# A change to a kernel

A Trainium2 kernel in raw Bass. Each change is traced through the code before it is run; then its result is given, and at the end why.

## The inputs

The reference program's inputs, by name, type and shape:

~~~text
x: float32 [8, 128, 128]
cond_1024: float32 [8, 128]
ctx_768: float32 [8, 128, 96]
L0_xcond_ln1_w: float32 [128]
L0_xcond_ln1_b: float32 [128]
L0_xcond_g1_w: float32 [128, 128]
L0_xcond_g1_b: float32 [128]
L0_xcond_b1_w: float32 [128, 128]
L0_xcond_b1_b: float32 [128]
L0_xcond_ln2_w: float32 [128]
L0_xcond_ln2_b: float32 [128]
L0_xcond_g2_w: float32 [128, 128]
L0_xcond_g2_b: float32 [128]
L0_xcond_b2_w: float32 [128, 128]
L0_xcond_b2_b: float32 [128]
L0_xcond_sa_wq: float32 [128, 1024]
L0_xcond_sa_wkv: float32 [128, 2048]
L0_xcond_sa_wo: float32 [1024, 128]
L0_xcond_sa_bo: float32 [128]
L0_xcond_ca_lnc_w: float32 [96]
L0_xcond_ca_lnc_b: float32 [96]
L0_xcond_ca_wq: float32 [128, 1024]
L0_xcond_ca_wkv: float32 [96, 2048]
L0_xcond_ca_wo: float32 [1024, 128]
L0_xcond_ca_bo: float32 [128]
L0_xcond_ff_w1: float32 [128, 512]
L0_xcond_ff_b1: float32 [512]
L0_xcond_ff_w2: float32 [512, 128]
L0_xcond_ff_b2: float32 [128]
L1_xcond_W_ada: float32 [128, 768]
L1_xcond_b_ada: float32 [768]
L1_xcond_W_qkv: float32 [128, 384]
L1_xcond_b_qkv: float32 [384]
L1_xcond_W_proj: float32 [128, 128]
L1_xcond_b_proj: float32 [128]
L1_xcond_W_ctx: float32 [96, 128]
L1_xcond_b_ctx: float32 [128]
L1_xcond_W_q: float32 [128, 128]
L1_xcond_W_k: float32 [128, 128]
L1_xcond_W_v: float32 [128, 128]
L1_xcond_W_out: float32 [128, 128]
L1_xcond_b_out: float32 [128]
L1_xcond_W_fc1: float32 [128, 512]
L1_xcond_b_fc1: float32 [512]
L1_xcond_W_fc2: float32 [512, 128]
L1_xcond_b_fc2: float32 [128]
~~~

## The kernel

This version passes the check below. Parts that the changes do not touch are left out, as marked.

~~~python
from contextlib import ExitStack
import numpy as np
import concourse.bass as bass
from concourse import mybir
F32 = mybir.dt.float32
BF16 = mybir.dt.bfloat16
ALU = mybir.AluOpType
ACT = mybir.ActivationFunctionType
AX = mybir.AxisListType
P = 128
B = 8
HALF = B // 2
BANK = HALF * P
DC = 96
H = 16
DH0 = 64
DH1 = 8
FF = 4
RUN = H // 2
RUNS = 4
ITEMS = RUNS * RUN
GROUPS = 4
SLOTS = H // GROUPS
GR = P // GROUPS
VW = 32
EPS0, EPS1 = 1e-5, 1e-6
VECS = ["g1_b", "b1_b", "g2_b", "b2_b", "ada1", "ada0", "ada3", "ada2", "ada5", "ada4", "ln1_w", "ln1_b", "ln2_w", "ln2_b",
        "lnc_w", "lnc_b", "b_q", "b_k", "b_v", "b_ctx"] + [f"ffb{c}" for c in range(FF)] + [f"fcb{c}" for c in range(FF)]
COL = {name: i for i, name in enumerate(VECS)}
ROWS = {name: i for i, name in enumerate(["sa_bo", "ca_bo", "ff_b2", "b_proj", "b_out", "b_fc2"])}
SQ = {name: i for i, name in enumerate(["q", "k", "v", "proj", "cq", "ck", "cv", "out", "ctx"])}
IDENT = 0
MASK = P
COND = MASK + SLOTS
VEC = COND + B
NFIRST = VEC + len(VECS)
COS = [NFIRST, NFIRST + P]
SIN = [NFIRST + 2 * P, NFIRST + 3 * P]
NSMALL = NFIRST + 4 * P
NMOD = 10
MOD_STAGES = [(0, 2), (2, NMOD)]
MODS = [0, 0, 2, 4, 6, 8]
SPLIT_XN = [[1, 2, 3, 4, 5], [1, 2, 3, 4]]
SPLIT_H = [[0, 1, 2, 3], [0, 1, 2, 3, 5]]
def place(s):
    return s // (2 * RUN), s // RUN % 2, s % RUN
def copied_by_act(s):
    return s < RUN or s % RUN in (0, 2, 4)
def swaps(m):
    return (m + 1) // 2
def build(nc, small_in, x_in, ctx_in, ctxT_in, wqkv_in, wswap_in, wmod_in, wsq_in, wff_in, row_in, out):
    es = ExitStack()
    with es:
        def sb(name, shape, dt=F32):
            return es.enter_context(nc.sbuf_tensor(name, shape, dt))
        def sem(name):
            return es.enter_context(nc.semaphore(name))
        def pair(name):
            return [sem(f"{name}{i}") for i in range(2)]
# ... lines 60 to 111 left out
        bank = [es.enter_context(nc.psum_tensor(f"bank{i}", [P, BANK], F32)) for i in range(8)]
        S, T, X, Y, O, W = bank[0:2], bank[2:4], bank[4], bank[5], bank[6], bank[7]
        SB = [S[0], S[1], X]
# ... lines 115 to 119 left out
        def vcol(name, n=P):
            return small[0:n, VEC + COL[name]:VEC + COL[name] + 1]
        def four(ap):
            return ap.rearrange("p (u t) -> p u t", u=HALF)
        def bcols(u):
            return slice(u * P, (u + 1) * P)
        def batches(half):
            return slice(HALF * half, HALF * (half + 1))
        def score_bank(s, hh):
            return SB[(2 * s + hh) % 3] if s < RUN else SB4[2 * (s % 2) + hh]
        def value_slots(half, hh):
            lanes = vst[:, half, :].rearrange("p (n w) -> p n w", w=2 * VW)
            return lanes[:, :, 48 * hh:48 * hh + DH1]
# ... lines 133 to 159 left out
        PROJ = [("ctx1", 0), ("ctx1", 1), ("ck", 0), ("ck", 1), ("cv", 0), ("cv", 1), ("q", 0), ("k", 0),
                ("q", 1), ("k", 1), ("cq", 0), ("cq", 1)]
        PROJ_BANK = [O, O, O, O, O, O, X, Y, Y, W, S[1], S[1]]
        AT = {what: i for i, what in enumerate(PROJ)}
        PROJ_SLOT = {9: 0, 10: 1, 17: 2, 18: 3, 25: 4, 26: 5}
        MLPS = {(0, 0): 0, (0, 1): 1, (1, 0): 2, (1, 1): 3}
# ... lines 166 to 168 left out
            def load_x(half):
                sp.dma_start(x[:, batches(half), :], x_in[batches(half), :, :].rearrange("b t d -> t b d")).then_inc(
                    ld_x[half], 16)
            def swap(m):
                for f in range(2):
                    sp.wait_ge(raw_out[f], m)
                    if m >= 2:
                        sp.wait_ge(roped[f], m - 1)
                    for e in range(2):
                        sp.dma_start(swp[e:P:2, m % 2, f, :], raw[1 - e:P:2, m % 2, f, :]).then_inc(swapped[f][m % 2], 16)
            def load(dst, src, done):
                sp.dma_start(dst, src).then_inc(done, 16)
# ... lines 181 to 212 left out
            def store(first, end):
                sp.dma_start(out[first:end, :, :].rearrange("b t d -> t b d"), x[:, first:end, :]).then_inc(stored, 16)
# ... lines 215 to 222 left out
            def inv_std(half, k):
                pool.wait_ge(ln_mv[half], k + 1)
                nc.gpsimd.tensor_tensor(rstd[:, half, :], vare[:, half, :], neg_half[:, 0:HALF], ALU.pow).then_inc(
                    ln_rstd[half], 1)
            def normalise_first(half, k):
                pool.wait_ge(ln_rstd[half], k + 1)
                for u in range(2):
                    last = nc.gpsimd.tensor_scalar(xn[:, HALF * half + u, :], x[:, HALF * half + u, :], mv[:, half, u, 0:1],
                                                   rstd[:, half, u:u + 1], ALU.subtract, ALU.mult)
                last.then_inc(ln_xn[half], 1)
            def context_inv_std(half):
                pool.wait_ge(ctx_mv, half + 1)
                nc.gpsimd.tensor_tensor(rstd_c[:, batches(half)], vare_c[:, batches(half)], neg_half[:, 0:HALF],
                                        ALU.pow).then_inc(ctx_rstd, 1)
            def clear_values(c0, c1):
                pool.memset(vst[:, :, :].rearrange("p a c -> p (a c)")[:, c0 * BANK:c1 * BANK], 0.0).then_inc(padded, 1)
            def ones_among_values():
                pool.wait_ge(padded, 3)
                lanes = vst[:, :, :].rearrange("p a (n w) -> p (a n) w", w=2 * VW)
                pool.memset(lanes[:, :, DH1:DH1 + 49:48], 1.0).then_inc(padded, 1)
            def rope_sine(m, f):
                pool.wait_ge(swapped[f][m % 2], 32 * swaps(m))
                nc.gpsimd.tensor_tensor(four(swp[:, m % 2, f, :]), four(swp[:, m % 2, f, :]), sin[f], ALU.mult).then_inc(
                    rope_sin[f], 1)
            def split_rows():
                pool.wait_ge(ld_rows, 16)
                src, done = rows, 0
                for j in range(3):
                    nc.gpsimd.tensor_copy(parts[:, j, :], src[:, :]).then_inc(row_part, 1)
                    done += 1
                    pool.wait_ge(row_part, done)
                    if j < 2:
                        nc.gpsimd.tensor_tensor(rest[:, :], src[:, :], parts[:, j, :], ALU.subtract).then_inc(row_part, 1)
                        done += 1
                        pool.wait_ge(row_part, done)
                        src = rest
            def mask_keys(a, half, j):
                pool.wait_ge(proj_out, AT["ck" if a else "k", half] + 1)
                if a:
                    for hh in range(2):
                        pool.wait_ge(scores1[hh], RUN * half + 2 * j + 2)
                ins = nc.gpsimd.tensor_scalar(km[:, half, j, :], k1[:, a, half, :], small[:, MASK + j:MASK + j + 1], None,
                                              ALU.mult)
                ins.then_inc(km_rest[half] if j else km_first[half], 1)
            def stage_values(half):
                pool.wait_ge(pv1, RUN * half + RUN)
                src = cv[:, half, :].rearrange("p (n h d) -> p n h d", h=2, d=DH1)
                for hh in range(2):
                    ins = nc.gpsimd.tensor_copy(value_slots(half, hh), src[:, :, hh, :])
                ins.then_inc(vst_out[half], 1)
            def l0_slot(s):
                if 0 <= s < ITEMS - 2:
                    pool.wait_ge(scores[0], s + 1)
                if 1 <= s + 1 < ITEMS - 1:
                    rope_sine(s + 1, 0)
                    rope_sine(s + 1, 1)
                background0(s)
# ... lines 280 to 325 left out
        def _(act):
            def load(dst, src, done):
                act.dma_start(dst, src).then_inc(done, 16)
            def load_wqkv(n):
                load(wqkv[:, n, :], wqkv_in[:, n, :], ld_wqkv[n])
            def load_table(i, func):
                nc.scalar.activation(primer[:, i:i + 1], small[:, 0:1], func)
            def scale_shift(k, half, src, first=0, end=HALF):
                act.wait_ge(ln_T[half], k + 1)
                if src is O:
                    act.wait_ge(ln_h_dve[half], SPLIT_H[half].index(k) + 1)
                act.wait_ge(mod_done, 1 if k < 2 else 2)
                j = MODS[k]
                for u in range(first, 2 if k in SPLIT_H[half] else end):
                    b = HALF * half + u
                    last = nc.scalar.activation(hT[:, half, bcols(u)], src[:, bcols(u)], ACT.Identity,
                                                bias=mod[:, j + 1, b:b + 1], scale=mod[:, j, b:b + 1])
                if end == HALF:
                    last.then_inc(ln_h[half], 1)
            def evacuate_raw(m, f):
                act.wait_ge(filled[f], m + 1)
                if m >= 3:
                    act.wait_ge(swapped[f][m % 2], 32 * swaps(m - 2))
                nc.scalar.activation(raw[:, m % 2, f, :], (X, Y)[f][:, :], ACT.Copy).then_inc(raw_out[f], 1)
            def evacuate_v(m):
                act.wait_ge(filled_v, m + 1)
                nc.scalar.activation(v0[:, m % 4, :], T[1][:, :], ACT.Copy).then_inc(v_out, 1)
            def exp0(s, hh):
                act.wait_ge(rowmax[hh], s + 1)
                for u in range(HALF):
                    last = nc.scalar.activation(prob[:, hh, bcols(u)], S[hh][:, bcols(u)], ACT.Exp,
                                                bias=nmax[:, s % 2, hh, u:u + 1], accum_out=zsum[:, s % 2, hh, u:u + 1])
                last.then_inc(exps[hh], 1)
            def copy_T0(s):
                act.wait_ge(probs_T[1], s + 1)
                nc.scalar.activation(probT[:, s % 2, 1, :], T[1][:, :], ACT.Copy).then_inc(copied[1], 1)
            def evacuate_o(s):
                act.wait_ge(pv, s + 1)
                nc.scalar.activation(oT[:, s % 2, :], O[:, :], ACT.Copy).then_inc(o_out, 1)
# ... lines 365 to 381 left out
            def evacuate_values(half):
                act.wait_ge(proj_v, half + 1)
                act.wait_ge(padded, 4)
                src = (T[1], Y)[half][:, :].rearrange("p (n h d) -> p n h d", h=2, d=DH1)
                for hh in range(2):
                    ins = nc.scalar.activation(value_slots(half, hh), src[:, :, hh, :], ACT.Copy)
                ins.then_inc(vst_out[half], 1)
            def context_scale_shift(half):
                act.wait_ge(ctx_T, half + 1)
                nc.scalar.activation(ctxnT[:, half, :], O[0:DC, :], ACT.Identity, bias=vcol("lnc_b", DC),
                                     scale=vcol("lnc_w", DC)).then_inc(ctx_h, 1)
            def gelu(layer, half, c, src):
                j = FF * MLPS[layer, half] + c
                act.wait_ge(up_done, j + 1)
                nc.scalar.activation(gT[:, c, :], src[:, :], ACT.Gelu_apprx_tanh if layer else ACT.Gelu,
                                     bias=vcol(f"{'fcb' if layer else 'ffb'}{c}")).then_inc(gelu_done, 1)
# ... lines 398 to 424 left out
            def background0(s):
                if s == 4:
                    scale_shift(0, 1, O)
                if s in (6, 8):
                    context_scale_shift(s // 2 - 3)
                if s in PROJ_SLOT:
                    evacuate_proj(*PROJ[PROJ_SLOT[s]])
                if s in (13, 21):
                    scale_shift(1, s // RUN - 1, O)
                if s == 30:
                    scale_shift(3, 0, X)
            def exp1(s, hh):
                act.wait_ge(rowmax1[hh], s + 1)
                for u in range(HALF):
                    last = nc.scalar.activation(prob1[:, s % 2, hh, bcols(u)], score_bank(s, hh)[:, bcols(u)], ACT.Exp,
                                                bias=nmax[:, s % 2, hh, u:u + 1])
                last.then_inc(exps1[hh], 1)
            def copy_T1(s):
                act.wait_ge(probs_T1[1], s + 1)
                nc.scalar.activation(probT1[:, s % 2, 1, :], T[1][:, :], ACT.Copy).then_inc(copied1[1], 1)
            def evacuate_o1(g):
                act.wait_ge(pv1, 4 * g + 4)
                nc.scalar.activation(oS[:, :], O[:, :], ACT.Copy).then_inc(os_out, 1)
            def evacuate_last_o1(first, end):
                act.wait_ge(pv1, ITEMS - 4 + end)
                act.wait_ge(back, 7)
                nc.scalar.activation(oS[:, first * P:end * P], O[:, first * P:end * P], ACT.Copy).then_inc(os_out, 1)
            def evacuate_attention(run):
                act.wait_ge(att_T, run + 1)
                if run < 2:
                    ins = nc.scalar.activation(oT[:, run % 2, :], Y[:, :], ACT.Identity, bias=vcol("b_v"))
                else:
                    ins = nc.scalar.activation(oT[:, run % 2, :], Y[:, :], ACT.Copy)
                ins.then_inc(att_out, 1)
            def l1_slot(s):
# ... lines 460 to 476 left out
                if s == 5:
                    exp1(s, 1)
                if 1 <= s <= ITEMS and copied_by_act(s):
                    copy_T1(s - 1)
                if s % 4 == 1 and 5 <= s <= ITEMS + 1:
                    evacuate_o1(s // 4 - 1)
                if s == 6:
                    scale_shift(3, 1, Y)
                if s < ITEMS and s != 5:
                    exp1(s, 1)
                background1(s)
            def background1(s):
                for run in range(3):
                    if s == RUN * run + 11:
                        evacuate_attention(run)
                if s == 3:
                    scale_shift(2, 1, Y)
                if s == 4:
                    load_table(2, ACT.Gelu)
                    for c in range(FF):
                        gelu(0, 1, c, (Y, W, S[1], T[1])[c])
                    load_table(3, ACT.Exp)
            def last_items():
                scale_shift(5, 0, Y, 0, 2)
                exp1(ITEMS - 1, 0)
                exp1(ITEMS - 1, 1)
                scale_shift(5, 0, Y, 2, HALF)
                evacuate_last_o1(0, 3)
                load_table(4, ACT.Gelu_apprx_tanh)
                evacuate_last_o1(3, 4)
                gelu(1, 0, 0, S[1])
                gelu(1, 0, 1, W)
                evacuate_attention(3)
                gelu(1, 0, 2, X)
                gelu(1, 0, 3, S[0])
                scale_shift(5, 1, Y)
                for c in range(FF):
                    gelu(1, 1, c, (S[0], S[1], X, T[0])[c])
# ... lines 515 to 531 left out
        def _(dve):
            links = [0]
            def link(ins):
                links[0] += 1
                ins.then_inc(dve_link, 1)
                dve.wait_ge(dve_link, links[0])
            def residual(r, half, src, done, count):
                xs = x[:, batches(half), :]
                dve.wait_ge(done, count)
                nc.vector.tensor_tensor(xs, xs, four(src[:, :]), ALU.add).then_inc(x_sum[half], 1)
                dve.wait_ge(x_sum[half], r + 1)
            def ln_stats(k, half):
                for u in range(HALF):
                    last = nc.vector.bn_stats(st[:, half, u, :], x[:, HALF * half + u, :])
                link(last)
            def ln_aggregate(k, half):
                for u in range(HALF):
                    last = nc.vector.bn_aggr(mv[:, half, u, :], st[:, half, u, :])
                link(last)
                nc.vector.tensor_scalar(vare[:, half, :], mv[:, half, :, 1], EPS0 if k < 3 else EPS1, None,
                                        ALU.add).then_inc(ln_mv[half], 1)
            def ln_normalise(k, half, first=0, end=HALF):
                split = k in SPLIT_XN[half]
                dve.wait_ge(ln_rstd[half], k + 1)
                for u in range(2 if split else first, end):
                    last = nc.vector.tensor_scalar(xn[:, HALF * half + u, :], x[:, HALF * half + u, :], mv[:, half, u, 0:1],
                                                   rstd[:, half, u:u + 1], ALU.subtract, ALU.mult)
                if end == HALF:
                    last.then_inc(ln_xn_dve[half] if split else ln_xn[half], 1)
            def scale_shift_last(k, half, src):
                dve.wait_ge(ln_T[half], k + 1)
                j = MODS[k]
                for u in range(2, HALF):
                    b = HALF * half + u
                    last = nc.vector.tensor_scalar(hT[:, half, bcols(u)], src[:, bcols(u)], mod[:, j, b:b + 1],
                                                   mod[:, j + 1, b:b + 1], ALU.mult, ALU.add)
                last.then_inc(ln_h_dve[half], 1)
            def context_stats(half):
                if half == 0:
                    dve.wait_ge(ld_ctx, 16)
                for b in range(HALF * half, HALF * (half + 1)):
                    last = nc.vector.bn_stats(st_c[:, b, :], ctx[:, b, :])
                link(last)
            def context_aggregate(half):
                for b in range(HALF * half, HALF * (half + 1)):
                    last = nc.vector.bn_aggr(mv_c[:, b, :], st_c[:, b, :])
                link(last)
                nc.vector.tensor_scalar(vare_c[:, batches(half)], mv_c[:, batches(half), 1], EPS0, None, ALU.add).then_inc(
                    ctx_mv, 1)
            def context_normalise(half, first):
                dve.wait_ge(ctx_rstd, half + 1)
                for b in range(HALF * half + first, HALF * half + first + 2):
                    last = nc.vector.tensor_scalar(ctx[:, b, :], ctx[:, b, :], mv_c[:, b, 0:1], rstd_c[:, b:b + 1],
                                                   ALU.subtract, ALU.mult)
                if first:
                    last.then_inc(ctx_n, 1)
            def silu_condition():
                dve.wait_ge(exp_c, 1)
                link(nc.vector.tensor_scalar(silu[:, 1, :], silu[:, 0, :], 1.0, None, ALU.add))
                link(nc.vector.reciprocal(silu[:, 2, :], silu[:, 1, :]))
                nc.vector.tensor_tensor(silu[:, 3, :], silu[:, 2, :], condT, ALU.mult).then_inc(silu_done, 1)
            def modulation(stage, src):
                (j0, j1), ln = MOD_STAGES[stage], ("ln1", "ln2")[stage]
                dve.wait_ge(mod_ps, stage + 1)
                bias = small[:, VEC + j0:VEC + j1].unsqueeze(2).broadcast_to([P, j1 - j0, B])
                products = src[:, 0:(j1 - j0) * B].rearrange("p (j b) -> p j b", b=B)
                nc.vector.tensor_tensor(mod[:, j0:j1, :], products, bias, ALU.add).then_inc(mod_read, 1)
                dve.wait_ge(mod_read, stage + 1)
                link(nc.vector.tensor_scalar(mod[:, j0:j1:2, :], mod[:, j0:j1:2, :], 1.0, None, ALU.add))
                link(nc.vector.scalar_tensor_tensor(mod[:, j0 + 1, :], mod[:, j0, :], vcol(f"{ln}_b"), mod[:, j0 + 1, :],
                                                    ALU.mult, ALU.add))
                nc.vector.tensor_scalar(mod[:, j0, :], mod[:, j0, :], vcol(f"{ln}_w"), None, ALU.mult).then_inc(mod_done, 1)
            def row_max(s, hh):
                dve.wait_ge(scores[hh], s + 1)
                nc.vector.tensor_reduce(nmax[:, s % 2, hh, :], four(S[hh][:, :]), AX.X, ALU.max, negate=True).then_inc(
                    rowmax[hh], 1)
            def normalise(s, hh):
                dve.wait_ge(exps[hh], s + 1)
                nc.vector.reciprocal(rz[:, s % 2, hh, :], zsum[:, s % 2, hh, :]).then_inc(recips[hh], 1)
                dve.wait_ge(recips[hh], s + 1)
                nc.vector.tensor_tensor(four(prob[:, hh, :]), four(prob[:, hh, :]),
                                        rz[:, s % 2, hh, :].unsqueeze(2).broadcast_to([P, HALF, P]), ALU.mult).then_inc(
                    norms[hh], 1)
            def copy_T0(s):
                dve.wait_ge(probs_T[0], s + 1)
                nc.vector.tensor_copy(probT[:, s % 2, 0, :], T[0][:, :]).then_inc(copied[0], 1)
            def rope_cosine(m, f):
                if m:
                    dve.wait_ge(raw_out[f], m)
                else:
                    dve.wait_ge(filled[f], 1)
                nc.vector.tensor_tensor(four(qk[:, m % 2, f, :]), four((X, Y)[f][:, :]), cos[f], ALU.mult).then_inc(
                    rope_cos[f], 1)
            def rope_sum(m, f):
                if m:
                    dve.wait_ge(rope_sin[f], m)
                else:
                    dve.wait_ge(first_sin[f], 1)
                dve.wait_ge(rope_cos[f], m + 1)
                nc.vector.tensor_tensor(qk[:, m % 2, f, :], qk[:, m % 2, f, :], swp[:, m % 2, f, :], ALU.add).then_inc(
                    roped[f], 1)
            def first_rope(f):
                dve.wait_ge(first_swap[f], 1)
                nc.vector.tensor_tensor(four(swp[:, 0, f, :]), four(S[f][:, :]), sin[f], ALU.mult).then_inc(first_sin[f], 1)
                rope_cosine(0, f)
                rope_sum(0, f)
            def l0_slot(s):
                if s >= 1 and s != 30:
                    normalise(s - 1, 1)
                row_max(s, 0)
# ... lines 642 to 659 left out
            def middle0(s):
                if s == 27:
                    ln_aggregate(2, 0)
            def shift0(s):
                if s == 4:
                    scale_shift_last(0, 1, O)
                if s in (13, 21):
                    scale_shift_last(1, s // RUN - 1, O)
                if s == 28:
                    scale_shift_last(2, 0, O)
# ... lines 670 to 704 left out
            def mask_first_keys(half):
                dve.wait_ge(proj_out, AT["k", half] + 1)
                nc.vector.tensor_scalar(km[:, half, 0, :], k1[:, 0, half, :], small[:, MASK:MASK + 1], None,
                                        ALU.mult).then_inc(km_first[half], 1)
            def row_max1(s, hh):
                dve.wait_ge(scores1[hh], s + 1)
                nc.vector.tensor_reduce(nmax[:, s % 2, hh, :], four(score_bank(s, hh)[:, :]), AX.X, ALU.max,
                                        negate=True).then_inc(rowmax1[hh], 1)
            def copy_T1(s, hh):
                dve.wait_ge(probs_T1[hh], s + 1)
                nc.vector.tensor_copy(probT1[:, s % 2, hh, :], T[hh][:, :]).then_inc(copied1[hh], 1)
# ... lines 716 to 764 left out
            def background1(s):
                for run in range(3):
                    e = RUN * run
                    if run and s == e + 8:
                        divide(2 * run)
                    if s == e + 10:
# ... lines 771 to 778 left out
            def last_items():
                row_max1(ITEMS - 1, 0)
                row_max1(ITEMS - 1, 1)
                for s in (ITEMS - 2, ITEMS - 1):
                    copy_T1(s, 0)
                    copy_T1(s, 1)
                divide(6)
                dve.wait_ge(o_norm, 7)
                divide(7)
                residual(4, 1, W, acc_done[1], 3)
                ln_stats(5, 1)
                ln_aggregate(5, 1)
                ln_normalise(5, 1)
                scale_shift_last(5, 1, W)
                residual(5, 0, T[1], acc_done[0], 4)
                for i in range(2):
                    dve.wait_ge(acc_done[1], 4 + i)
                    xs = x[:, HALF + 2 * i:HALF + 2 * i + 2, :]
                    nc.vector.tensor_tensor(xs, xs, four((W, Y)[i][:, :])[:, 2 * i:2 * i + 2, :], ALU.add).then_inc(x_sum[1], 1)
# ... lines 798 to 822 left out
        def _(pe):
            def mm(o, lhsT, rhs, start, stop):
                return nc.tensor.matmul(o, lhsT, rhs, start=start, stop=stop, skip_group_check=True)
            def keep_warm(count, dst):
                for _ in range(count):
                    mm(dst[:, :], idle[:, 0:P], idle[:, :], True, True)
            def transpose_norm(k, half, dst):
                pe.wait_ge(ln_xn[half], k + 1)
                if k in SPLIT_XN[half]:
                    pe.wait_ge(ln_xn_dve[half], SPLIT_XN[half].index(k) + 1)
                for u in range(HALF):
                    last = nc.tensor.transpose(dst[u // 2][:, bcols(u)], xn[:, HALF * half + u, :], ident)
                last.then_inc(ln_T[half], 1)
            def wait_hT(k, half):
                pe.wait_ge(ln_h[half], k + 1)
                if k in SPLIT_H[half]:
                    pe.wait_ge(ln_h_dve[half], SPLIT_H[half].index(k) + 1)
            def seed(name, dst, first=0, end=HALF):
                pe.wait_ge(row_moved, 48)
                cols = slice(ROWS[name] * P, (ROWS[name] + 1) * P)
                mm(four(dst[:, :])[:, first:end, :], ones[:, :],
                   parts_row[:, cols].unsqueeze(1).broadcast_to([3, end - first, P]), True, False)
            def modulation(stage, dst):
                j0, j1 = MOD_STAGES[stage]
                pe.wait_ge(ld_mod[stage], 16 * (stage + 1))
                for j in range(j0, j1):
                    last = mm(dst[:, (j - j0) * B:(j - j0 + 1) * B], wmod[:, bcols(j)],
                              condT if j < 4 else silu[:, 3, :], True, True)
                last.then_inc(mod_ps, 1)
            def fill(m, f):
                a, half, n = place(m)
                if n == 0:
                    wait_hT(a, half)
                    if a:
                        pe.wait_ge(ctx_h, half + 1)
                if half == 0 and f == 0:
                    pe.wait_ge(ld_wqkv[a * RUN + n], 16)
                kv, width = (ctxnT, DC) if a else (hT, P)
# ... lines 861 to 930 left out
            def project_out(s):
                a, half, n = place(s)
                if n == 0:
                    if s:
                        run = s // RUN - 1
                        pe.wait_ge(x_sum[run % 2], run // 2 + 1)
                    seed("ca_bo" if a else "sa_bo", W)
                pe.wait_ge(o_out, s + 1)
                for u in range(HALF):
                    last = mm(W[:, bcols(u)], oT[:, s % 2, bcols(u)], wqkv[:, a * RUN + n, 3 * P:], False, False)
                last.then_inc(wo_done, 1)
            def project_values(half):
                dst = (T[1], Y)[half]
                if half:
                    pe.wait_ge(o_norm, 1)
                else:
                    pe.wait_ge(copied[1], 31)
                for u in range(HALF):
                    last = mm(dst[:, bcols(u)], hT[:, half, bcols(u)], wsq[:, SQ["v"] * P:(SQ["v"] + 1) * P], True, True)
                last.then_inc(proj_v, 1)
            def project(what, half):
                i = AT[what, half]
                dst = PROJ_BANK[i]
                if i == 0:
                    pe.wait_ge(ld_sq, 32)
                    pe.wait_ge(ld_ctxT, 16)
                if what in ("ck", "cv"):
                    pe.wait_ge(proj_out, AT["ctx1", half] + 1)
                if what == "q":
                    wait_hT(3, half)
                if what == "cq":
                    wait_hT(4, half)
                weights = wsq[0:DC if what == "ctx1" else P, SQ["ctx" if what == "ctx1" else what] * P:][:, 0:P]
                src = {"ctx1": ctxT, "ck": ctx1T, "cv": ctx1T}.get(what, hT)
                if what == "cv":
                    for u in range(HALF):
                        last = mm(dst[:, bcols(u)], src[:, half, bcols(u)], weights, True, True)
                else:
                    last = mm(dst[:, :], weights, src[:, half, :], True, True)
                last.then_inc(proj, 1)
            def up(layer, half, c, dst):
                off = 2 * FF * P * layer
                if c == 0:
                    wait_hT(5 if layer else 2, half)
                    pe.wait_ge(ld_ff, 64)
                mm(dst[:, :], wff[:, off + c * P:off + (c + 1) * P], hT[:, half, :], True, True).then_inc(up_done, 1)
            def down(layer, half, dst, first=0, end=FF):
                off = 2 * FF * P * layer
                if first == 0:
                    seed("b_fc2" if layer else "ff_b2", dst)
                for c in range(first, end):
                    pe.wait_ge(gelu_done, FF * MLPS[layer, half] + c + 1)
                    for u in range(HALF):
                        last = mm(dst[:, bcols(u)], gT[:, c, bcols(u)], wff[:, off + (FF + c) * P:off + (FF + c + 1) * P],
                                  False, False)
                if end == FF:
                    last.then_inc(acc_done[half], 1)
            def fill_swapped(f):
                mm(S[f][:, :], wswap[:, f * P:(f + 1) * P], hT[:, 0, :], True, True).then_inc(first_swap[f], 1)
            def first_fills():
                wait_hT(0, 0)
                pe.wait_ge(ld_wqkv[0], 16)
                pe.wait_ge(ld_swap, 16)
                fill_swapped(1)
                fill(0, 1)
                fill_swapped(0)
                fill(0, 0)
                fill(0, 2)
                fill(1, 0)
                fill(1, 1)
            def l0_slot(s):
                score(s)
                if s == 0:
                    fill(1, 2)
                if s >= 1:
                    transpose_probs(s - 1, 1)
                if s + 2 < ITEMS:
                    fill(s + 2, 0)
                if s >= 2:
                    project_out(s - 2)
                if s == 30:
                    prob_values(29)
                if s != 29:
                    background0(s)
                if s == 0:
                    fill(2, 1)
                    fill(2, 2)
                elif s + 2 < ITEMS:
                    fill(s + 2, 2)
                    fill(s + 2, 1)
                if s == 29:
                    background0(s)
                if s == 31:
                    project("q", 0)
                    project("k", 0)
                    project_values(0)
                if s == 31:
                    prob_values(s - 1)
                transpose_probs(s, 0)
                if 1 <= s < 30:
                    prob_values(s - 1)
                if s == 28:
                    pe.wait_ge(exps[0], 29)
                    up(0, 0, 0, S[0])
                    pe.wait_ge(exps[1], 29)
                    up(0, 0, 1, S[1])
                    pe.wait_ge(rope_cos[0], 31)
                    up(0, 0, 2, X)
                    pe.wait_ge(v_out, 31)
                    up(0, 0, 3, T[1])
            def background0(s):
                if s >= 2:
                    pe.wait_ge(o_out, s - 1)
                if s == 4:
                    transpose_norm(0, 1, [O, O])
                if s in (6, 8):
                    half = s // 2 - 3
                    pe.wait_ge(ctx_n, half + 1)
                    for u in range(HALF):
                        last = nc.tensor.transpose(O[0:DC, bcols(u)], ctx[:, HALF * half + u, :], ident)
                    last.then_inc(ctx_T, 1)
                if s in PROJ_SLOT:
                    project(*PROJ[PROJ_SLOT[s]])
                if s in (13, 21):
                    transpose_norm(1, s // RUN - 1, [O, O])
                if s == 15:
                    pe.wait_ge(silu_done, 1)
                    modulation(1, O)
                if s == 28:
                    transpose_norm(2, 0, [O, O])
                if s == 29:
                    down(0, 0, O)
                if s == 30:
                    pe.wait_ge(rope_cos[0], ITEMS)
                    pe.wait_ge(rope_cos[1], ITEMS)
                    transpose_norm(3, 0, [X, Y])
            def score1(s):
                a, half, n = place(s)
                j = n // 2
                if n == 0:
                    pe.wait_ge(proj_out, AT["cq" if a else "q", half] + 1)
                    pe.wait_ge(km_first[half], a + 1)
                elif n % 2 == 0:
                    pe.wait_ge(km_rest[half], (SLOTS - 1) * a + j)
                if s >= 1:
                    pe.wait_ge(exps1[0], s if s < RUN else s - 1)
                if s >= 2:
                    pe.wait_ge(exps1[1], s - 1)
                if s == 5:
                    pe.wait_ge(gelu_done, FF + 3)
                if s == RUN:
                    pe.wait_ge(proj_out, AT["k", 1] + 1)
                for u in range(HALF):
                    for hh in range(2):
                        g = (2 * n + hh) % GROUPS
                        lanes = slice(GR * g, GR * (g + 1))
                        ins = mm(score_bank(s, hh)[:, bcols(u)], q1[lanes, half, bcols(u)], km[lanes, half, j, bcols(u)],
                                 True, True)
                        if u == HALF - 1:
                            ins.then_inc(scores1[hh], 1)
            def transpose_probs1(s, hh):
                pe.wait_ge(exps1[hh], s + 1)
                if s:
                    pe.wait_ge(copied1[hh], s)
                if s == 4 and hh:
                    pe.wait_ge(gelu_done, 2 * FF)
                for u in range(HALF):
                    last = nc.tensor.transpose(T[hh][:, bcols(u)], prob1[:, s % 2, hh, bcols(u)], ident)
                last.then_inc(probs_T1[hh], 1)
            def prob_values1(s):
                a, half, n = place(s)
                for hh in range(2):
                    pe.wait_ge(copied1[hh], s + 1)
                if n == 0:
                    pe.wait_ge(vst_out[half], a + 1)
                if s == 0:
                    pe.wait_ge(o_out, ITEMS)
                if s % 4 == 0 and s:
                    pe.wait_ge(os_out, s // 4)
                if s == ITEMS - 1:
                    pe.wait_ge(os_out, 8)
                for u in range(HALF):
                    for hh in range(2):
                        c = (u * H + 2 * n + hh) * VW
                        last = mm(O[VW * u:VW * (u + 1), bcols(s % 4)], vst[:, half, c:c + VW], probT1[:, s % 2, hh, bcols(u)],
                                  hh == 0, hh == 1)
                last.then_inc(pv1, 1)
            def turn_back(g):
                pe.wait_ge(os_out, g + 1)
                if g == 0:
                    pe.wait_ge(proj_out, AT["q", 1] + 1)
                elif g == 1:
                    pe.wait_ge(vst_out[1], 1)
                elif g == 6:
                    pe.wait_ge(exps1[1], ITEMS - 1)
                elif g == 7:
                    wait_hT(5, 0)
                elif g % 2:
                    pe.wait_ge(o_norm, g)
                else:
                    pe.wait_ge(ln_h[(g // 2 - 1) % 2], 5 + (g // 2 - 1) // 2)
                for i in range(4):
                    if (g, i) == (7, 3):
                        pe.wait_ge(os_out, 9)
                    last = nc.tensor.transpose((W if g == 6 else Y)[:, bcols(i)], oS[:, bcols(i)], ident)
                last.then_inc(back, 1)
            def attention_T(run):
                pe.wait_ge(o_norm, 2 * run + 2)
                for u in range(HALF):
                    last = nc.tensor.transpose(Y[:, bcols(u)], oN[:, HALF * (run % 2) + u, :], ident)
                last.then_inc(att_T, 1)
            def project_attention(run):
                pe.wait_ge(att_out, run + 1)
                if run == 3:
                    pe.wait_ge(gelu_done, 2 * FF + 2)
                dst = Y if run < 3 else W
                seed("b_out" if run // 2 else "b_proj", dst)
                weights = wsq[:, SQ["out" if run // 2 else "proj"] * P:][:, 0:P]
                for u in range(HALF):
                    last = mm(dst[:, bcols(u)], oT[:, run % 2, bcols(u)], weights, False, False)
                last.then_inc(acc_done[run % 2], 1)
            def l1_slot(s):
                if s < ITEMS:
                    score1(s)
                if s == 0:
                    transpose_probs(ITEMS - 1, 1)
                    project_out(ITEMS - 2)
                    prob_values(ITEMS - 1)
                if s == 5:
                    down(0, 1, Y, first=1)
                for run in range(3):
                    if s == RUN * run + 12:
                        project_attention(run)
                    if s == RUN * run + 14:
                        transpose_norm(4 + run // 2, run % 2, [Y, Y])
                if s == RUN - 1:
                    project("q", 1)
                    project("k", 1)
                if s == RUN:
                    turn_back(0)
                if s in (2 * RUN - 1, 3 * RUN - 1):
                    pe.wait_ge(exps1[0], s)
                    project("cq", s // RUN - 1)
                if 2 <= s <= ITEMS + 1:
                    prob_values1(s - 2)
                if 1 <= s <= ITEMS:
                    transpose_probs1(s - 1, 0)
                    transpose_probs1(s - 1, 1)
                if s == RUN:
                    project_values(1)
                background1(s)
            def background1(s):
                for run in range(3):
                    e = RUN * run
                    if run and s == e + 8:
                        turn_back(2 * run)
                    if s == e + 10:
                        turn_back(2 * run + 1)
                    if s == e + 11:
                        attention_T(run)
                if s == 1:
                    project_out(ITEMS - 1)
                if s == 3:
                    transpose_norm(2, 1, [Y, W])
                if s == 4:
                    up(0, 1, 0, Y)
                    up(0, 1, 1, W)
                    pe.wait_ge(exps1[1], 4)
                    up(0, 1, 2, S[1])
                    pe.wait_ge(copied1[1], 4)
                    up(0, 1, 3, T[1])
                    pe.wait_ge(gelu_done, FF + 1)
                    down(0, 1, Y, end=1)
                if s == 6:
                    transpose_norm(3, 1, [Y, W])
            def last_items():
                score1(31)
                prob_values1(29)
                transpose_probs1(30, 0)
                transpose_probs1(30, 1)
                turn_back(6)
                transpose_probs1(31, 0)
                prob_values1(30)
                transpose_probs1(31, 1)
                pe.wait_ge(exps1[0], ITEMS - 1)
                up(1, 0, 0, S[1])
                prob_values1(31)
                turn_back(7)
                pe.wait_ge(o_norm, 7)
                up(1, 0, 1, W)
                attention_T(3)
                up(1, 0, 2, X)
                project_attention(3)
                up(1, 0, 3, S[0])
                down(1, 0, T[1], end=3)
                transpose_norm(5, 1, [Y, W])
                down(1, 0, T[1], first=3)
                pe.wait_ge(gelu_done, 3 * FF)
                for c in range(FF):
                    up(1, 1, c, (S[0], S[1], X, T[0])[c])
                for i in range(2):
                    seed("b_fc2", (W, Y)[i], 2 * i, 2 * i + 2)
                    for c in range(FF):
                        pe.wait_ge(gelu_done, 3 * FF + c + 1)
                        for u in (2 * i, 2 * i + 1):
                            off = (3 * FF + c) * P
                            last = mm((W, Y)[i][:, bcols(u)], gT[:, c, bcols(u)], wff[:, off:off + P], False, False)
                    last.then_inc(acc_done[1], 1)
            pe.wait_ge(presets, 2)
            keep_warm(11, Y)
            pe.wait_ge(ld_small, 16)
            modulation(0, Y)
            keep_warm(8, X)
            transpose_norm(0, 0, [T[0], T[1]])
            pe.wait_ge(mod_read, 1)
            first_fills()
            for s in range(ITEMS):
                l0_slot(s)
            for s in range(ITEMS - 1):
                l1_slot(s)
            last_items()
def _packed(i):
    def pad(a):
        return np.concatenate([a, np.zeros((P - a.shape[0], *a.shape[1:]), a.dtype)], axis=0)
    wqkv = []
    for a in ("sa", "ca"):
        q, kv, o = i[f"L0_xcond_{a}_wq"], pad(i[f"L0_xcond_{a}_wkv"]), i[f"L0_xcond_{a}_wo"]
        for s in range(RUN):
            c = slice(P * s, P * (s + 1))
            wqkv.append(np.concatenate([q[:, c], kv[:, c], kv[:, H * DH0:][:, c], o[c, :]], axis=1))
    pairs = np.arange(P) ^ 1
    wswap = np.concatenate([wqkv[0][:, 0:P][:, pairs], wqkv[0][:, P:2 * P][:, pairs]], axis=1)
    order = np.concatenate([np.arange(DH1) + DH1 * (g + GROUPS * s) for g in range(GROUPS) for s in range(SLOTS)])
    wq1, wk1, wv1 = (i["L1_xcond_W_qkv"][:, P * j:P * (j + 1)] for j in range(3))
    ada = [i["L1_xcond_W_ada"][:, P * j:P * (j + 1)] for j in (1, 0, 3, 2, 5, 4)]
    wmod = np.concatenate([i["L0_xcond_g1_w"], i["L0_xcond_b1_w"], i["L0_xcond_g2_w"], i["L0_xcond_b2_w"], *ada], axis=1)
    wsq = np.concatenate([wq1[:, order], wk1[:, order], wv1, i["L1_xcond_W_proj"], i["L1_xcond_W_q"][:, order],
                          i["L1_xcond_W_k"][:, order], i["L1_xcond_W_v"], i["L1_xcond_W_out"], pad(i["L1_xcond_W_ctx"])],
                         axis=1)
    def down(a):
        return a.reshape(FF, P, P).transpose(1, 0, 2).reshape(P, FF * P)
    wff = np.concatenate([i["L0_xcond_ff_w1"], down(i["L0_xcond_ff_w2"]), i["L1_xcond_W_fc1"], down(i["L1_xcond_W_fc2"])],
                         axis=1)
    bqkv = i["L1_xcond_b_qkv"].reshape(3, P)
    b_ada = i["L1_xcond_b_ada"].reshape(6, P)
    vecs = [i["L0_xcond_" + n] for n in ("g1_b", "b1_b", "g2_b", "b2_b")] + [b_ada[j] for j in (1, 0, 3, 2, 5, 4)]
    vecs += [i["L0_xcond_" + n] for n in ("ln1_w", "ln1_b", "ln2_w", "ln2_b")]
    vecs += [pad(i["L0_xcond_ca_lnc_w"]), pad(i["L0_xcond_ca_lnc_b"]), bqkv[0][order], bqkv[1][order], bqkv[2],
             i["L1_xcond_b_ctx"]]
    vecs += list(i["L0_xcond_ff_b1"].reshape(FF, P)) + list(i["L1_xcond_b_fc1"].reshape(FF, P))
    rows = np.concatenate([i["L0_xcond_sa_bo"], i["L0_xcond_ca_bo"], i["L0_xcond_ff_b2"], i["L1_xcond_b_proj"],
                           i["L1_xcond_b_out"], i["L1_xcond_b_fc2"]]).reshape(-1, P)
    chan = np.arange(P) % DH0
    inv = (np.float32(1.0) / np.float32(10000.0) ** (np.arange(0, DH0, 2, dtype=np.float32) / np.float32(DH0)))
    ang = (np.arange(P, dtype=np.float32)[:, None] * inv.astype(np.float32)[None, :]).astype(np.float32)
    cos, sin = np.cos(ang).T[chan // 2], np.sin(ang).T[chan // 2]
    sin = np.where(chan[:, None] % 2 == 0, -sin, sin)
    scale = np.float32(DH0 ** -0.5)
    mask = (np.arange(P)[:, None] % GR // DH1 == np.arange(SLOTS)[None, :])
    first = np.concatenate([np.eye(P), mask], axis=1).astype(np.float32)
    tables = np.concatenate([scale * cos, cos, scale * sin, sin], axis=1).astype(np.float32)
    small = np.concatenate([first, i["cond_1024"].T, np.stack(vecs, axis=1), tables], axis=1)
    return {
        "small": small, "x": i["x"], "ctx": i["ctx_768"], "ctxT": i["ctx_768"].reshape(B * P, DC).T,
        "wqkv": np.stack(wqkv, axis=1), "wswap": wswap, "wmod": wmod, "wsq": wsq, "wff": wff, "row": rows,
    }
def kernel(**inputs):
    import concourse.bacc as bacc
    from concourse.bass_utils import run_bass_kernel_spmd
    nc = bacc.Bacc("TRN2", target_bir_lowering=False, num_devices=1)
    arrays, args = {}, []
    for name, a in _packed({k: np.asarray(v) for k, v in inputs.items()}).items():
        arrays[f"in_{name}"] = np.ascontiguousarray(a)
        args.append(nc.dram_tensor(f"in_{name}", a.shape, F32, kind="ExternalInput").ap())
    args.append(nc.dram_tensor("out_x", (B, P, P), F32, kind="ExternalOutput").ap())
    build(nc, *args)
    return run_bass_kernel_spmd(nc, [arrays], core_ids=[0]).results[0]["out_x"]
~~~

## The check

Each version is built for the chip and then run in the instruction-level simulator with its race detector on. The run must end, and the outputs must be finite and agree with the reference within bounds. A version can fail by a data race, a semaphore race, a deadlock, NaN or inf, wrong values, a read of memory that it has not written, or a refusal by the build. The simulator fills memory that was never written with NaN and refuses most reads of bytes that still belong to an earlier tile.

## Change 1, to the kernel above

~~~diff
--- before.py
+++ after.py
@@ -1171,7 +1171,8 @@
                 if s in (2 * RUN - 1, 3 * RUN - 1):
                     pe.wait_ge(exps1[0], s)
                     project("cq", s // RUN - 1)
-                if 2 <= s <= ITEMS + 1:
+                if s % 2 and s >= 3:
+                    prob_values1(s - 3)
                     prob_values1(s - 2)
                 if 1 <= s <= ITEMS:
                     transpose_probs1(s - 1, 0)
~~~

### Trace

1. The diff has one hunk, in PE `l1_slot`. The guard `if 2 <= s <= ITEMS + 1` becomes `if s % 2 and s >= 3`, and `prob_values1(s - 3)` is added before `prob_values1(s - 2)`. It touches bank O, `vst`, `probT1[s % 2]`, and the semaphores `copied1`, `vst_out`, `o_out`, `os_out` and `pv1`.

2. Which items run? The PE loop is `for s in range(ITEMS - 1)`, so s = 0..30. Before, s = 2..30 gave items 0..28, and `last_items` gave 29, 30 and 31. Now s = 3 gives 0 and 1, s = 5 gives 2 and 3, s = 17 gives 14 and 15, and s = 29 gives 26 and 27. Slot 30 is even and gives nothing. The first `prob_values1` call in `last_items` is still `prob_values1(29)`. Item 28 is therefore issued nowhere in the printed PE code.

3. Is a `probT1` half overwritten before its delayed reader? Items 0 and 1 are transposed in slots 1 and 2 and fill halves 0 and 1. Slot 3 reads both, then transposes item 2, whose copy waits `probs_T1[hh] >= 3`. Slot 4 transposes item 3 into half 1, and item 1 was read in slot 3. Slot 17 reads items 14 and 15, then transposes 16. The Trainium skill states that matmuls complete in program order, so `probs_T1` follows the earlier reads. This closes for items 0..27.

4. Do the paired calls block on `copied1`? In slot 5, item 3 needs `copied1[hh] >= 4`. Item 3 was transposed in slot 4, and this is the same wait that slot 5 had before. Items 2k are merely one slot later.

5. Are the group handshakes still met? Item 4g+3 remains in slot 4g+5, where ACT's `evacuate_o1(g)` waits `pv1 >= 4 * g + 4`. Item 4(g+1) moves to slot 4g+7 and waits `os_out >= g + 1`, which ACT gives in its slot 4g+5. For g = 0 this is `pv1` = 4 in slot 5, with item 4 in slot 7. `stage_values` needs 8 and 16, reached in slots 9 and 17 as before. `turn_back(1)` in slot 10 needs `os_out >= 2`, from ACT slot 9. None of these is newly starved.

6. Does the bank-wide start flag harm O? Each (u, head pair) runs `hh == 0` and then `hh == 1` back to back in its own quadrant and columns, so a later item's clear of the written bits strikes no open sum.

7. Item 28 also carried `pe.wait_ge(os_out, 7)`. Can item 29 then write O while `evacuate_o1(6)` reads it? ACT runs `evacuate_o1(6)` in slot 29, before `exp1(29, 1)`. That exp raises `exps1[1]` to 30. `score1(31)` waits `exps1[1] >= 30` before `prob_values1(29)`, and the skill gives ACT as strict FIFO. The retained path through `exps1[1]` thus places the read ahead of the write, and no collision precedes the tail.

8. The tail with real counts. After slot 29, `pv1` = 28. ACT's `evacuate_o1(6)` passes and `os_out` = 7. On PE, `prob_values1(29)` makes `pv1` = 29. `turn_back(6)` needs `os_out >= 7` and passes, raising `back` to 7 once `exps1[1]` reaches 31. `prob_values1(30)` makes `pv1` = 30.

9. Next, `prob_values1(31)` executes `if s == ITEMS - 1: pe.wait_ge(os_out, 8)`. The eighth increment comes from `evacuate_last_o1(0, 3)`, which first waits `pv1 >= ITEMS - 4 + end` = 31. With 28 missing, `pv1` stands at 30, and its 31st increment could only come from item 31, behind the PE wait. PE waits on ACT and ACT waits on PE. Formerly items 0..30 gave 31 and the pair was released.

10. Could another increment rescue either side? The printed increments of `pv1` are only in `prob_values1`. `os_out` comes only from `evacuate_o1` and `evacuate_last_o1`. ACT's loop lines are left out, but `exp1(31, …)` stands in ACT `last_items`, which fits slots 0..30. An `evacuate_o1(7)` would itself need `pv1 >= 32`. Left-out parts of `divide` and `background1` do not alter this cycle.

11. Weighing: the pairing itself looks sound up to item 27, while the odd-only guard loses item 28. Unwritten O columns and a bad attention result would follow only if the tail could finish. The circular wait between `os_out >= 8` and `pv1 >= 31` holds on every schedule and should be met first, so a hang is the forecast.

Verdict before the run: it deadlocks (chance of passing: 2 in 100).

### Result

The version deadlocked.

~~~text
DeadlockException: Deadlock detected!
simulate(): machine quiescent with 50 timeline(s) still parked — deadlock:
  core 0 I-1826: parked on SemWait { wait: SyncWait { sync_type: semaphore, id: 217, ant_name: Some("pv1"), wait_mode: sem_ge_imm, wait_value: Some(31), wait_reg: None }, receive_overhead_ns: 4 }
  core 0 I-3168: parked on SemWait { wait: SyncWait { sync_type: semaphore, id: 219, ant_name: Some("back"), wait_mode: sem_ge_imm, wait_value: Some(8), wait_reg: None }, receive_overhead_ns: 7 }
  core 0 I-352: parked on SemWait { wait: SyncWait { sync_type: semaphore, id: 157, ant_name: Some("x_sum0"), wait_mode: sem_ge_imm, wait_value: Some(6), wait_reg: None }, receive_overhead_ns: 0 }
[cut]
~~~

## Trying a fix

Steps 2 and 9 found it: `pv1` `wait_value: Some(31)` is `evacuate_last_o1(0, 3)`, stuck at 30 because item 28 is never issued. `back` 8 and `x_sum0` 6 lie downstream; the message is cut before any `os_out` wait. The tail must issue 28 before 29, pairing them.

~~~diff
--- before.py
+++ after.py
@@ -1207,4 +1207,5 @@
             def last_items():
                 score1(31)
+                prob_values1(28)
                 prob_values1(29)
                 transpose_probs1(30, 0)
~~~

Items 0 to 30 now give `pv1` = 31 before `prob_values1(31)` waits for `os_out` 8, so ACT can supply it. Item 28 waits for `os_out` 7 and `copied1` 29, both fed by earlier work, and reads half 0 before item 30 is transposed. The remaining risk is a left-out line that needs item 28 before `score1(31)`, or an ordering fault in the earlier pairs that the hang hid; the printed handshakes show none. Chance of passing: 93 in 100.

The patched version passed the check.

The run confirms that the restored item 28 releases the tail and that no second fault that the check can see lay behind the hang; the patched version was not run on a chip. The patch cures the fault and completes the pairing with 28 and 29. It gives up only item 28's old place in slot 30. The parked `x_sum0` wait may stand on a left-out line, but its sixth increment is that of `residual(5, 0, T[1], acc_done[0], 4)`, and the fourth increment of `acc_done[0]` comes from `down(1, 0, T[1], first=3)`, which PE issues after `prob_values1(31)`.

## Why change 1 failed

The rule comes from the code: every count that a wait needs must be produced by work that does not stand behind that wait. Before the change, slots 2 to 30 issued one item each and met the tail at `prob_values1(29)` without a gap. A chip would hang too (not run): the Trainium skill's page on debugging hangs names unsatisfiable semaphore waits as a cause.

The trace in hindsight. The forecast was right, and steps 2 and 9 decide the case.

Step 11 is false in "Unwritten O columns": item 28 uses `bcols(s % 4)` = block 0, which item 24 had already written, so stale values would remain there.

The pass of the patched version settles, for the simulator, that the pairing in steps 3 to 6 and the late item 4(g+1) cause no fault that the check can see. Step 10 touched left-out lines of `divide` and `background1` but did not rest on them. Step 7 needed only the printed `exps1[1]` path and ACT's slot order for item 29; with item 28 back, its own `os_out` >= 7 wait again orders the write to O directly.

To carry over. When a change alters which slots of a pipelined loop issue which items, list the items issued up to the loop's last slot and in the tail, and compare the semaphore total with the constants the tail waits for.
